# Deeper table ring, piecewise loading of the first-layer weights, and one more feature moved from the one-hot path to the gather path

A Trainium2 kernel in raw Bass, reviewed for correctness before it was run.

## The reference

~~~python
import numpy as np
import jax
import jax.numpy as jnp
def _softmax(x, axis=-1):
    return jax.nn.softmax(x, axis=axis)
def _gelu(x):
    return jax.nn.gelu(x, approximate=True)
def _silu(x):
    return jax.nn.silu(x)
def _sigmoid(x):
    return jax.nn.sigmoid(x)
def _layernorm(x, axis=-1, eps=1e-05):
    m = jnp.mean(x, axis=axis, keepdims=True)
    v = jnp.var(x, axis=axis, keepdims=True)
    return (x - m) / jnp.sqrt(v + eps)
def _scatter_add(tgt, idx, src, axis=0):
    return tgt.at[idx].add(src)
def _segment_sum(src, seg, n):
    return jax.ops.segment_sum(src, seg, n)
kernel_name = 'mk_dlrm_tower_d1_rec_r8_5a60a1'
def setup_inputs(seed: int=0):
    np.random.seed(seed)
    _w = jnp.asarray
    def _rec_inputs():
        import jax
        import jax.numpy as jnp
        _tk = jax.random.key(seed)
        ids = jnp.stack([jax.random.randint(jax.random.fold_in(_tk, 200 + f), (512,), 0, v, jnp.int32) for f, v in enumerate([1250, 12500, 1000, 1000, 1250, 1250, 1000, 1000, 1000, 12500, 125000, 12500, 1250, 12500, 12500, 12500, 1250, 12500, 12500, 1000, 1250, 1000, 1250, 1000, 1250, 1000])], axis=1)
        tbl_0 = 0.05 * jax.random.normal(jax.random.fold_in(_tk, 500 + 0), (1250, 128), jnp.float32)
        tbl_1 = 0.05 * jax.random.normal(jax.random.fold_in(_tk, 500 + 1), (12500, 128), jnp.float32)
        tbl_2 = 0.05 * jax.random.normal(jax.random.fold_in(_tk, 500 + 2), (1000, 128), jnp.float32)
        tbl_3 = 0.05 * jax.random.normal(jax.random.fold_in(_tk, 500 + 3), (1000, 128), jnp.float32)
        tbl_4 = 0.05 * jax.random.normal(jax.random.fold_in(_tk, 500 + 4), (1250, 128), jnp.float32)
        tbl_5 = 0.05 * jax.random.normal(jax.random.fold_in(_tk, 500 + 5), (1250, 128), jnp.float32)
        tbl_6 = 0.05 * jax.random.normal(jax.random.fold_in(_tk, 500 + 6), (1000, 128), jnp.float32)
        tbl_7 = 0.05 * jax.random.normal(jax.random.fold_in(_tk, 500 + 7), (1000, 128), jnp.float32)
        tbl_8 = 0.05 * jax.random.normal(jax.random.fold_in(_tk, 500 + 8), (1000, 128), jnp.float32)
        tbl_9 = 0.05 * jax.random.normal(jax.random.fold_in(_tk, 500 + 9), (12500, 128), jnp.float32)
        tbl_10 = 0.05 * jax.random.normal(jax.random.fold_in(_tk, 500 + 10), (125000, 128), jnp.float32)
        tbl_11 = 0.05 * jax.random.normal(jax.random.fold_in(_tk, 500 + 11), (12500, 128), jnp.float32)
        tbl_12 = 0.05 * jax.random.normal(jax.random.fold_in(_tk, 500 + 12), (1250, 128), jnp.float32)
        tbl_13 = 0.05 * jax.random.normal(jax.random.fold_in(_tk, 500 + 13), (12500, 128), jnp.float32)
        tbl_14 = 0.05 * jax.random.normal(jax.random.fold_in(_tk, 500 + 14), (12500, 128), jnp.float32)
        tbl_15 = 0.05 * jax.random.normal(jax.random.fold_in(_tk, 500 + 15), (12500, 128), jnp.float32)
        tbl_16 = 0.05 * jax.random.normal(jax.random.fold_in(_tk, 500 + 16), (1250, 128), jnp.float32)
        tbl_17 = 0.05 * jax.random.normal(jax.random.fold_in(_tk, 500 + 17), (12500, 128), jnp.float32)
        tbl_18 = 0.05 * jax.random.normal(jax.random.fold_in(_tk, 500 + 18), (12500, 128), jnp.float32)
        tbl_19 = 0.05 * jax.random.normal(jax.random.fold_in(_tk, 500 + 19), (1000, 128), jnp.float32)
        tbl_20 = 0.05 * jax.random.normal(jax.random.fold_in(_tk, 500 + 20), (1250, 128), jnp.float32)
        tbl_21 = 0.05 * jax.random.normal(jax.random.fold_in(_tk, 500 + 21), (1000, 128), jnp.float32)
        tbl_22 = 0.05 * jax.random.normal(jax.random.fold_in(_tk, 500 + 22), (1250, 128), jnp.float32)
        tbl_23 = 0.05 * jax.random.normal(jax.random.fold_in(_tk, 500 + 23), (1000, 128), jnp.float32)
        tbl_24 = 0.05 * jax.random.normal(jax.random.fold_in(_tk, 500 + 24), (1250, 128), jnp.float32)
        tbl_25 = 0.05 * jax.random.normal(jax.random.fold_in(_tk, 500 + 25), (1000, 128), jnp.float32)
        _rk = jax.random.fold_in(_tk, 7)
        r_dense_proj = -0.000520686 + 1.00062 * jax.random.normal(jax.random.fold_in(_rk, 101), (512, 128), jnp.float32)
        W_top1 = 0.0405887 * jax.random.normal(jax.random.fold_in(_tk, 801), (607, 512), jnp.float32)
        W_top2 = 0.0441942 * jax.random.normal(jax.random.fold_in(_tk, 802), (512, 256), jnp.float32)
        W_top3 = 0.0625 * jax.random.normal(jax.random.fold_in(_tk, 803), (256, 1), jnp.float32)
        b_top1 = jnp.zeros((512,), jnp.float32)
        b_top2 = jnp.zeros((256,), jnp.float32)
        return (r_dense_proj, ids, tbl_0, tbl_1, tbl_2, tbl_3, tbl_4, tbl_5, tbl_6, tbl_7, tbl_8, tbl_9, tbl_10, tbl_11, tbl_12, tbl_13, tbl_14, tbl_15, tbl_16, tbl_17, tbl_18, tbl_19, tbl_20, tbl_21, tbl_22, tbl_23, tbl_24, tbl_25, W_top1, b_top1, W_top2, b_top2, W_top3)
    r_dense_proj, ids, tbl_0, tbl_1, tbl_2, tbl_3, tbl_4, tbl_5, tbl_6, tbl_7, tbl_8, tbl_9, tbl_10, tbl_11, tbl_12, tbl_13, tbl_14, tbl_15, tbl_16, tbl_17, tbl_18, tbl_19, tbl_20, tbl_21, tbl_22, tbl_23, tbl_24, tbl_25, W_top1, b_top1, W_top2, b_top2, W_top3 = _rec_inputs()
    def _L0_rec_setup():
        import jax, jax.numpy as jnp
        import numpy as np
        key = jax.random.key(seed)
        k1, k2 = jax.random.split(key)
        B, N_SPARSE, D = (2048, 26, 128)
        dense_proj = jax.random.normal(k1, (B, D), dtype=jnp.float32)
        sparse_embs = jax.random.normal(k2, (B, N_SPARSE, D), dtype=jnp.float32)
        return {'dense_proj': dense_proj, 'sparse_embs': sparse_embs}
    _L0_rec_all = _L0_rec_setup()
    _L0_rec_in = {k: v for k, v in _L0_rec_all.items() if k in ()}
    del _L0_rec_all
    return {'r_dense_proj': r_dense_proj, 'ids': ids, 'tbl_0': tbl_0, 'tbl_1': tbl_1, 'tbl_2': tbl_2, 'tbl_3': tbl_3, 'tbl_4': tbl_4, 'tbl_5': tbl_5, 'tbl_6': tbl_6, 'tbl_7': tbl_7, 'tbl_8': tbl_8, 'tbl_9': tbl_9, 'tbl_10': tbl_10, 'tbl_11': tbl_11, 'tbl_12': tbl_12, 'tbl_13': tbl_13, 'tbl_14': tbl_14, 'tbl_15': tbl_15, 'tbl_16': tbl_16, 'tbl_17': tbl_17, 'tbl_18': tbl_18, 'tbl_19': tbl_19, 'tbl_20': tbl_20, 'tbl_21': tbl_21, 'tbl_22': tbl_22, 'tbl_23': tbl_23, 'tbl_24': tbl_24, 'tbl_25': tbl_25, 'W_top1': W_top1, 'b_top1': b_top1, 'W_top2': W_top2, 'b_top2': b_top2, 'W_top3': W_top3}
def reference(r_dense_proj, ids, tbl_0, tbl_1, tbl_2, tbl_3, tbl_4, tbl_5, tbl_6, tbl_7, tbl_8, tbl_9, tbl_10, tbl_11, tbl_12, tbl_13, tbl_14, tbl_15, tbl_16, tbl_17, tbl_18, tbl_19, tbl_20, tbl_21, tbl_22, tbl_23, tbl_24, tbl_25, W_top1, b_top1, W_top2, b_top2, W_top3):
    import jax
    import jax.numpy as jnp
    def _L0_rec_ref(dense_proj, sparse_embs):
        import jax, jax.numpy as jnp
        import numpy as np
        all_vecs = jnp.concatenate([dense_proj[:, None, :], sparse_embs], axis=1)
        n = all_vecs.shape[1]
        interactions = jnp.einsum('bnd,bmd->bnm', all_vecs, all_vecs)
        rows, cols = np.triu_indices(n, k=1)
        interact_flat = interactions[:, rows, cols]
        return jnp.concatenate([dense_proj, interact_flat], axis=1)
    e = jnp.stack([tbl_0[ids[:, 0]], tbl_1[ids[:, 1]], tbl_2[ids[:, 2]], tbl_3[ids[:, 3]], tbl_4[ids[:, 4]], tbl_5[ids[:, 5]], tbl_6[ids[:, 6]], tbl_7[ids[:, 7]], tbl_8[ids[:, 8]], tbl_9[ids[:, 9]], tbl_10[ids[:, 10]], tbl_11[ids[:, 11]], tbl_12[ids[:, 12]], tbl_13[ids[:, 13]], tbl_14[ids[:, 14]], tbl_15[ids[:, 15]], tbl_16[ids[:, 16]], tbl_17[ids[:, 17]], tbl_18[ids[:, 18]], tbl_19[ids[:, 19]], tbl_20[ids[:, 20]], tbl_21[ids[:, 21]], tbl_22[ids[:, 22]], tbl_23[ids[:, 23]], tbl_24[ids[:, 24]], tbl_25[ids[:, 25]]], axis=1)
    z = _L0_rec_ref(r_dense_proj, e)
    z = z.reshape(z.shape[0], -1)
    h = jnp.concatenate([z, r_dense_proj], axis=1)
    h = jnp.maximum(h @ W_top1 + b_top1, 0.0)
    h = jnp.maximum(h @ W_top2 + b_top2, 0.0)
    y = h @ W_top3
    return y
_drawn_inputs = setup_inputs
def setup_inputs(seed=0):
    import zlib
    import numpy as np
    out = dict(_drawn_inputs(seed))
    spreads = {'b_top1': (0.0, 0.1), 'b_top2': (0.0, 0.1)}
    factors = {}
    for name, (base, spread) in spreads.items():
        noise = np.random.default_rng([zlib.crc32(name.encode()), seed]).standard_normal(out[name].shape)
        drawn = base * np.exp(spread * noise) if base else spread * noise
        out[name] = jnp.asarray(drawn.astype(out[name].dtype))
    for name, factor in factors.items():
        out[name] = (out[name] * factor).astype(out[name].dtype)
    return out
~~~

## The kernel before

This version passed the check below.

~~~python
from contextlib import ExitStack
import concourse.bass as bass
from concourse import mybir
F32 = mybir.dt.float32
F32R = mybir.dt.float32r
I32 = mybir.dt.int32
ALU = mybir.AluOpType
ACT = mybir.ActivationFunctionType
P = 128
TILES = 4
D = 128
FEATURES = 26
VECS = FEATURES + 1
NPAIRS = VECS * (VECS - 1) // 2
S = 4
QUAD = P // S
COLS = VECS - 1
GPB = 4
PAIRS = 4
GROUPS = 2 * GPB
PAIR_Q = GROUPS * S
HID1, HID2 = 512, 256
BATCHES = [[0, 1, 4, 5], [9, 10, 11, 12], [13, 14, 15, 16], [17, 18, 19, 20], [22, 24]]
ONEHOT = [f for f in range(FEATURES) if not any(f in b for b in BATCHES)]
NB = len(BATCHES)
NH = len(ONEHOT)
GSLOTS = 8
ACT_HOT = 1
HP, HK = 125, 4
KT = -(-COLS // S)
CWIDTH = [min(KT, COLS - KT * c) for c in range(S)]
ONE_ROW = VECS
def order_of_work():
    out = [("dense",)]
    feeds = [("batch", t, i) for t in range(TILES) for i in range(NB)]
    gathers = 0
    for o in range(NH):
        out.append(("onehot", o))
        while feeds and gathers + len(BATCHES[feeds[0][2]]) <= 4 * o + 3:
            gathers += len(BATCHES[feeds[0][2]])
            out.append(feeds.pop(0))
    for t in range(TILES):
        mlp = [("l1", t - 1), ("h1t", t - 1), ("l2", t - 1)] if t else []
        own = [f for f in feeds if f[1] == t]
        feeds = [f for f in feeds if f[1] > t]
        for f in own:
            out.append(f)
        for u in range(PAIRS):
            if u == PAIRS - 1 and feeds and t + 1 < TILES - 1:
                out.append(feeds.pop(0))
            out.append(("gram", t, u))
            if u < PAIRS - 1 and feeds:
                out.append(feeds.pop(0))
            if mlp:
                out.append(mlp.pop(0))
                if u == 0 and feeds:
                    out.append(feeds.pop(0))
    t = TILES - 1
    out += [("l1", t), ("h1t", t), ("l2", t)]
    return out
STEPS = order_of_work()
FILLS = [s for s in STEPS if s[0] in ("dense", "onehot", "batch")]
FILL_OF = {s: i for i, s in enumerate(FILLS)}
LAST_FILL = [max(i for i, s in enumerate(FILLS) if s[0] != "batch" or s[1] == t) for t in range(TILES)]
LAST_HOT = FILL_OF[("onehot", NH - 1)]
BY_DVE = [i > LAST_HOT and i % 2 == 0 for i in range(len(FILLS))]
W1_STEPS = [("onehot", o) for o in range(2, NH)] + [("gram", 0, u) for u in range(PAIRS)]
W1_AFTER = {step: [k for k in range(KT) if k * len(W1_STEPS) // KT == i] for i, step in enumerate(W1_STEPS)}
def build(nc, ins, out):
    tables = [ins[f"tbl_{f}"] for f in range(FEATURES)]
    W1, W2 = ins["W_top1"], ins["W_top2"]
    assert all(tables[f].shape[0] == HP * 2 * HK for f in ONEHOT)
    with ExitStack() as ctx:
        def sb(name, shape, dt):
            return ctx.enter_context(nc.sbuf_tensor(name, shape, dt))
        def sem(name):
            return ctx.enter_context(nc.semaphore(name))
        vec = sb("vec", [P, TILES, P, QUAD], F32)
        gathered = sb("gathered", [P, GSLOTS, 4, D], F32)
        dense = sb("dense", [P, TILES, D], F32)
        ids_sb = sb("ids_sb", [P, TILES, FEATURES], I32)
        ident = sb("ident", [P, P], F32)
        row_id_i = sb("row_id_i", [P, 2 * HK], I32)
        row_id = sb("row_id", [P, 2 * HK], F32)
        minus_row_id = sb("minus_row_id", [P, 2 * HK], F32)
        one_col = sb("one_col", [P, 1], F32)
        tab_raw = sb("tab_raw", [P, 2, 2 * HK * D], F32)
        ids_bc = sb("ids_bc", [P, 2, TILES * P], I32)
        tab_hi = sb("tab_hi", [P, 2, HK, D], F32R)
        tab_lo = sb("tab_lo", [P, 2, HK, D], F32R)
        hot = sb("hot", [P, 2, HK, TILES * P], F32R)
        w1_raw = sb("w1_raw", [P, KT, HID1], F32)
        w1_hi = sb("w1_hi", [P, KT, HID1], F32R)
        w1_lo = sb("w1_lo", [P, KT, HID1], F32R)
        w1_dense = sb("w1_dense", [P, HID1], F32)
        w1_second = sb("w1_second", [P, HID1], F32)
        w2_sb = sb("w2_sb", [P, 4, HID2], F32)
        b2_sb = sb("b2_sb", [1, HID2], F32)
        ones = sb("ones", [1, P], F32)
        w3_bc = sb("w3_bc", [P, HID2], F32)
        prod = sb("prod", [P, 2, KT, PAIR_Q], F32)
        prod_hi = sb("prod_hi", [P, 2, KT, P], F32R)
        prod_lo = sb("prod_lo", [P, 2, KT, P], F32R)
        h1 = sb("h1", [P, HID1], F32)
        h1t = sb("h1t", [P, 4, P], F32)
        y = sb("y", [P, TILES], F32)
        fill_ps = ctx.enter_context(nc.psum_tensor("fill_ps", [P, 2, 512], F32))
        gram_ps = ctx.enter_context(nc.psum_tensor("gram_ps", [P, 2, 2, 512], F32))
        mlp_ps = ctx.enter_context(nc.psum_tensor("mlp_ps", [P, 512], F32))
        h1t_ps = ctx.enter_context(nc.psum_tensor("h1t_ps", [P, 4, P], F32))
        ids_landed = sem("ids_landed")
        dense_landed = sem("dense_landed")
        w1_landed = sem("w1_landed")
        dense_w1_landed = sem("dense_w1_landed")
        w2_landed = sem("w2_landed")
        w3_landed = sem("w3_landed")
        table_landed = [sem(f"table_landed{i}") for i in range(2)]
        bc_landed = [sem(f"bc_landed{i}") for i in range(2)]
        batch_landed = [sem(f"batch_landed{i}") for i in range(GSLOTS)]
        ident_zeroed = sem("ident_zeroed")
        ident_made = sem("ident_made")
        row_ids_made = sem("row_ids_made")
        row_ids_cast = sem("row_ids_cast")
        pads_zeroed = sem("pads_zeroed")
        prod_zeroed = sem("prod_zeroed")
        ones_row_set = sem("ones_row_set")
        ones_set = sem("ones_set")
        tab_hi_made = sem("tab_hi_made")
        tab_lo_made = sem("tab_lo_made")
        distance_made = sem("distance_made")
        hot_made_act = sem("hot_made_act")
        hot_made_dve = sem("hot_made_dve")
        first_half_used = sem("first_half_used")
        fill_made = sem("fill_made")
        fill_copied_act = sem("fill_copied_act")
        fill_copied_dve = sem("fill_copied_dve")
        gram_made = sem("gram_made")
        packed_act = sem("packed_act")
        packed_dve = sem("packed_dve")
        prod_hi_made = sem("prod_hi_made")
        prod_lo_made = sem("prod_lo_made")
        w1_summed = sem("w1_summed")
        w1_hi_made = sem("w1_hi_made")
        w1_lo_made = sem("w1_lo_made")
        l1_made = sem("l1_made")
        h1_made = sem("h1_made")
        h1t_made = sem("h1t_made")
        h1t_copied = sem("h1t_copied")
        l2_made = sem("l2_made")
        y_made = sem("y_made")
        out_written = sem("out_written")
        def fill_copy(copy, step, bank):
            src = fill_ps[:, bank, :]
            if step[0] == "onehot":
                return copy(vec[:, :, :, ONEHOT[step[1]] + 1], src.rearrange("p (q t) -> p t q", t=TILES))
            if step[0] == "dense":
                return copy(vec[:, :, :, 0], src.rearrange("p (t q) -> p t q", t=TILES))
            fs = BATCHES[step[2]]
            n, first, by = len(fs), fs[0] + 1, fs[1] - fs[0]
            slots = vec[:, step[1], :, :]
            if all(b - a == by for a, b in zip(fs, fs[1:])):
                return copy(slots[:, :, first:fs[-1] + 2:by].rearrange("p q n -> p n q"),
                            src[:, 0:n * P].rearrange("p (n q) -> p n q", n=n))
            gap = fs[2] - fs[0]
            assert by == 1 and fs == [fs[0], fs[0] + 1, fs[0] + gap, fs[0] + gap + 1]
            return copy(slots[:, :, first:first + 2 * gap].rearrange("p q (a n) -> p a n q", a=2)[:, :, 0:2, :],
                        src.rearrange("p (a n q) -> p a n q", a=2, n=2))
        def wait_copied(eng, i):
            n = sum(BY_DVE[:i + 1])
            eng.wait_ge(fill_copied_act, i + 1 - n)
            if n:
                eng.wait_ge(fill_copied_dve, n)
        def wait_half_used(eng, o, h):
            if h == 0:
                eng.wait_ge(first_half_used, o + 1)
            else:
                eng.wait_ge(fill_made, FILL_OF[("onehot", o)] + 1)
        def pack(copy, i, quadrants):
            for s in quadrants:
                own = gram_ps[QUAD * s:QUAD * s + VECS, i % 2, :, 0:GPB * S * COLS] \
                    .rearrange("p b (g a) -> p b g a", g=GPB)
                to = prod[:, i % 2, :, :].rearrange("p j (b g s) -> p b g j s", b=2, s=S)
                for c in range(S):
                    m = s * COLS + KT * c
                    last = copy(to[QUAD * c:QUAD * c + VECS, :, :, 0:CWIDTH[c], s],
                                own[:, :, :, m:m + CWIDTH[c]])
            return last
        block = ctx.enter_context(nc.Block())
        @block.sync
        def _(sp):
            def load_table(o):
                f = ONEHOT[o]
                if o >= 2:
                    sp.wait_ge(hot_made_dve, 2 * (o - 1))
                    sp.wait_ge(hot_made_act, 2 * (o - 1))
                sp.dma_start(ids_bc[:, o % 2, :], ins["ids_t"][f:f + 1, :].to_broadcast([P, TILES * P])) \
                    .then_inc(bc_landed[o % 2], 16)
                if o >= 2:
                    sp.wait_ge(tab_lo_made, 2 * (o - 1))
                src = tables[f].rearrange("(p k) d -> p (k d)", p=HP)
                for a, b in ((0, 112), (112, HP)):
                    sp.dma_start(tab_raw[a:b, o % 2, :], src[a:b, :]).then_inc(table_landed[o % 2], 16)
            sp.dma_start(ids_sb[:], ins["ids"].rearrange("(q t) f -> q t f", t=TILES)).then_inc(ids_landed, 16)
            load_table(0)
            sp.dma_start(dense[:], ins["r_dense_proj"].rearrange("(q t) d -> q t d", t=TILES)) \
                .then_inc(dense_landed, 16)
            load_table(1)
            load_table(2)
            sp.dma_start(w1_dense[:], W1[0:D, :]).then_inc(dense_w1_landed, 16)
            sp.dma_start(w1_second[:], W1[D + NPAIRS:D + NPAIRS + D, :]).then_inc(dense_w1_landed, 16)
            load_table(3)
            sp.dma_start(w1_raw[:], ins["w1_pairs"].rearrange("k p n -> p k n")).then_inc(w1_landed, 16)
            load_table(4)
            sp.dma_start(w2_sb[:], W2.rearrange("(k p) n -> p k n", p=P)).then_inc(w2_landed, 16)
            sp.dma_start(b2_sb[:], ins["b_top2"].rearrange("(a n) -> a n", a=1)).then_inc(w2_landed, 16)
            sp.dma_start(w3_bc[:], ins["W_top3"].rearrange("n o -> o n").to_broadcast([P, HID2])) \
                .then_inc(w3_landed, 16)
            for o in range(5, NH):
                load_table(o)
            sp.wait_ge(y_made, TILES)
            sp.dma_start(out.rearrange("(q t) o -> q (t o)", t=TILES), y[:]).then_inc(out_written, 16)
            sp.wait_ge(out_written, 16)
        @block.gpsimd
        def _(pool):
            nc.gpsimd.memset(ident[:], 0.0).then_inc(ident_zeroed, 1)
            nc.gpsimd.iota(row_id_i[:], pattern=[[1, 2 * HK]], base=0, channel_multiplier=2 * HK) \
                .then_inc(row_ids_made, 1)
            pool.wait_ge(ident_zeroed, 1)
            nc.gpsimd.affine_select(out=ident[:], in_=ident[:], compare_op=ALU.not_equal, fill=1.0, base=0,
                                    pattern=[[-1, P]], channel_multiplier=1).then_inc(ident_made, 1)
            nc.gpsimd.memset(prod[:], 0.0).then_inc(prod_zeroed, 1)
            pool.wait_ge(ids_landed, 16)
            for t in range(TILES):
                for i in range(NB):
                    n = t * NB + i
                    if n >= GSLOTS:
                        old = n - GSLOTS
                        pool.wait_ge(fill_made, FILL_OF[("batch", old // NB, old % NB)] + 1)
                    for j, f in enumerate(BATCHES[i]):
                        pool.indirect_dma_start(
                            out=gathered[:, n % GSLOTS, j, :], out_offset=None, in_=tables[f],
                            in_offset=bass.IndirectOffsetOnAxis(ap=ids_sb[:, t, f:f + 1], axis=0),
                        ).then_inc(batch_landed[n % GSLOTS], 16)
        @block.scalar
        def _(act):
            def half_table(o, h):
                c = 2 * o + h
                act.wait_ge(row_ids_cast, 2)
                act.wait_ge(bc_landed[o % 2], 16 * (o // 2 + 1))
                if o >= 1:
                    wait_half_used(act, o - 1, h)
                for j in range(ACT_HOT):
                    k = HK * h + j
                    nc.scalar.activation(hot[0:HP, h, j, :], ids_bc[0:HP, o % 2, :], ACT.Abs,
                                         bias=minus_row_id[0:HP, k:k + 1]).then_inc(distance_made, 1)
                act.wait_ge(table_landed[o % 2], 32 * (o // 2 + 1))
                src = tab_raw[0:HP, o % 2, h * HK * D:(h + 1) * HK * D].rearrange("p (k d) -> p k d", d=D)
                nc.scalar.copy(tab_hi[0:HP, h, :, :], src).then_inc(tab_hi_made, 1)
                act.wait_ge(distance_made, ACT_HOT * (c + 1))
                act.wait_ge(ones_set, 2)
                for j in range(ACT_HOT):
                    last = nc.scalar.activation(hot[0:HP, h, j, :], hot[0:HP, h, j, :].bitcast(F32), ACT.Relu,
                                                bias=one_col[0:HP, :], scale=-1.0)
                last.then_inc(hot_made_act, 1)
            half_table(0, 0)
            half_table(0, 1)
            for step in STEPS:
                kind = step[0]
                if kind in ("dense", "onehot", "batch"):
                    if kind == "onehot" and step[1] + 1 < NH:
                        half_table(step[1] + 1, 0)
                    i = FILL_OF[step]
                    if not BY_DVE[i]:
                        act.wait_ge(fill_made, i + 1)
                        act.wait_ge(pads_zeroed, 1)
                        fill_copy(nc.scalar.copy, step, i % 2).then_inc(fill_copied_act, 1)
                    if kind == "onehot" and step[1] + 1 < NH:
                        half_table(step[1] + 1, 1)
                elif kind == "gram":
                    _, t, u = step
                    i = PAIRS * t + u
                    act.wait_ge(gram_made, i + 1)
                    if i == 0:
                        act.wait_ge(ones_row_set, 1)
                    if i >= 2:
                        act.wait_ge(prod_lo_made, i - 1)
                        act.wait_ge(prod_hi_made, i - 1)
                    pack(nc.scalar.copy, i, (0, 1)).then_inc(packed_act, 1)
                    act.wait_ge(packed_act, i + 1)
                    act.wait_ge(packed_dve, i + 1)
                    if t >= 2:
                        act.wait_ge(l1_made, t - 1)
                    nc.scalar.copy(prod_hi[:, t % 2, :, PAIR_Q * u:PAIR_Q * (u + 1)], prod[:, i % 2, :, :]) \
                        .then_inc(prod_hi_made, 1)
                elif kind == "l1":
                    t = step[1]
                    act.wait_ge(l1_made, t + 1)
                    if t >= 1:
                        act.wait_ge(h1t_made, t)
                    nc.scalar.activation(h1[:], mlp_ps[:], ACT.Relu).then_inc(h1_made, 1)
                elif kind == "h1t":
                    t = step[1]
                    act.wait_ge(h1t_made, t + 1)
                    if t >= 1:
                        act.wait_ge(l2_made, t)
                    nc.scalar.copy(h1t[:], h1t_ps[:]).then_inc(h1t_copied, 1)
                for k in W1_AFTER.get(step, ()):
                    act.wait_ge(w1_landed, 16)
                    nc.scalar.copy(w1_hi[:, k, :], w1_raw[:, k, :]).then_inc(w1_hi_made, 1)
        @block.vector
        def _(dve):
            nc.vector.memset(ones[:], 1.0).then_inc(ones_set, 1)
            nc.vector.memset(one_col[:], 1.0).then_inc(ones_set, 1)
            dve.wait_ge(row_ids_made, 1)
            nc.vector.tensor_copy(row_id[:], row_id_i[:]).then_inc(row_ids_cast, 1)
            nc.vector.tensor_scalar(minus_row_id[:], row_id_i[:], -1.0, None, ALU.mult).then_inc(row_ids_cast, 1)
            nc.vector.memset(vec[:, :, :, VECS:QUAD], 0.0).then_inc(pads_zeroed, 1)
            dve.wait_ge(prod_zeroed, 1)
            nc.vector.memset(prod[0:QUAD, :, 0, :], 1.0).then_inc(ones_row_set, 1)
            dve.wait_ge(row_ids_cast, 2)
            def half_table(o, h):
                c = 2 * o + h
                dve.wait_ge(bc_landed[o % 2], 16 * (o // 2 + 1))
                if o >= 1:
                    wait_half_used(dve, o - 1, h)
                for j in range(ACT_HOT, HK):
                    k = HK * h + j
                    last = nc.vector.tensor_scalar(hot[0:HP, h, j, :], ids_bc[0:HP, o % 2, :],
                                                   row_id[0:HP, k:k + 1], None, ALU.is_equal)
                last.then_inc(hot_made_dve, 1)
                dve.wait_ge(tab_hi_made, c + 1)
                src = tab_raw[0:HP, o % 2, h * HK * D:(h + 1) * HK * D].rearrange("p (k d) -> p k d", d=D)
                nc.vector.tensor_tensor(tab_lo[0:HP, h, :, :], src, tab_hi[0:HP, h, :, :].bitcast(F32),
                                        ALU.subtract).then_inc(tab_lo_made, 1)
            half_table(0, 0)
            half_table(0, 1)
            for step in STEPS:
                kind = step[0]
                if kind in ("dense", "onehot", "batch"):
                    if kind == "onehot" and step[1] + 1 < NH:
                        half_table(step[1] + 1, 0)
                        half_table(step[1] + 1, 1)
                    i = FILL_OF[step]
                    if BY_DVE[i]:
                        dve.wait_ge(fill_made, i + 1)
                        fill_copy(nc.vector.tensor_copy, step, i % 2).then_inc(fill_copied_dve, 1)
                    if kind == "onehot" and step[1] == NH - 1:
                        dve.wait_ge(dense_w1_landed, 32)
                        nc.vector.tensor_tensor(w1_dense[:], w1_dense[:], w1_second[:], ALU.add) \
                            .then_inc(w1_summed, 1)
                elif kind == "gram":
                    _, t, u = step
                    i = PAIRS * t + u
                    dve.wait_ge(gram_made, i + 1)
                    if i == 0:
                        dve.wait_ge(ones_row_set, 1)
                    if i >= 2:
                        dve.wait_ge(prod_hi_made, i - 1)
                        dve.wait_ge(prod_lo_made, i - 1)
                    pack(nc.vector.tensor_copy, i, (2, 3)).then_inc(packed_dve, 1)
                    dve.wait_ge(prod_hi_made, i + 1)
                    if t >= 2:
                        dve.wait_ge(l1_made, t - 1)
                    cols = slice(PAIR_Q * u, PAIR_Q * (u + 1))
                    nc.vector.tensor_tensor(prod_lo[:, t % 2, :, cols], prod[:, i % 2, :, :],
                                            prod_hi[:, t % 2, :, cols].bitcast(F32), ALU.subtract) \
                        .then_inc(prod_lo_made, 1)
                elif kind == "l2":
                    t = step[1]
                    dve.wait_ge(l2_made, t + 1)
                    if t == 0:
                        dve.wait_ge(w3_landed, 16)
                    nc.vector.scalar_tensor_tensor(out=mlp_ps[:, 0:HID2], in0=mlp_ps[:, 0:HID2], scalar=0.0,
                                                   in1=w3_bc[:], op0=ALU.max, op1=ALU.mult,
                                                   accum_out=y[:, t:t + 1]).then_inc(y_made, 1)
                for k in W1_AFTER.get(step, ()):
                    dve.wait_ge(w1_hi_made, k + 1)
                    nc.vector.tensor_tensor(w1_lo[:, k, :], w1_raw[:, k, :], w1_hi[:, k, :].bitcast(F32),
                                            ALU.subtract).then_inc(w1_lo_made, 1)
        @block.tensor
        def _(pe):
            for step in STEPS:
                kind = step[0]
                if kind in ("dense", "onehot", "batch"):
                    i = FILL_OF[step]
                    if i >= 2:
                        wait_copied(pe, i - 2)
                    if kind == "onehot":
                        o = step[1]
                        for h in range(2):
                            c = 2 * o + h
                            pe.wait_ge(hot_made_dve, c + 1)
                            pe.wait_ge(hot_made_act, c + 1)
                            pe.wait_ge(tab_lo_made, c + 1)
                            for j in range(HK):
                                nc.tensor.matmul(fill_ps[:, i % 2, :], tab_hi[0:HP, h, j, :], hot[0:HP, h, j, :],
                                                 start=(h == 0 and j == 0), stop=False)
                                last = nc.tensor.matmul(fill_ps[:, i % 2, :], tab_lo[0:HP, h, j, :],
                                                        hot[0:HP, h, j, :], start=False,
                                                        stop=(h == 1 and j == HK - 1))
                            last.then_inc(first_half_used if h == 0 else fill_made, 1)
                        continue
                    if kind == "dense":
                        pe.wait_ge(ident_made, 1)
                        pe.wait_ge(dense_landed, 16)
                        vectors = [dense[:, t, :] for t in range(TILES)]
                    else:
                        n, size = step[1] * NB + step[2], len(BATCHES[step[2]])
                        pe.wait_ge(batch_landed[n % GSLOTS],
                                   16 * sum(len(BATCHES[k % NB]) for k in range(n % GSLOTS, n + 1, GSLOTS)))
                        vectors = [gathered[:, n % GSLOTS, j, :] for j in range(size)]
                    for j, v in enumerate(vectors):
                        last = nc.tensor.transpose(fill_ps[:, i % 2, j * P:(j + 1) * P], v, ident[:])
                    last.then_inc(fill_made, 1)
                elif kind == "gram":
                    _, t, u = step
                    i = PAIRS * t + u
                    if u == 0:
                        wait_copied(pe, LAST_FILL[t])
                    if i == 0:
                        pe.wait_ge(pads_zeroed, 1)
                    if i >= 2:
                        pe.wait_ge(packed_act, i - 1)
                        pe.wait_ge(packed_dve, i - 1)
                    for g in range(GROUPS):
                        q0 = PAIR_Q * u + S * g
                        b, gb = g // GPB, g % GPB
                        last = nc.tensor.matmul(gram_ps[:, i % 2, b, gb * S * COLS:(gb + 1) * S * COLS],
                                                vec[:, t, q0:q0 + S, :].rearrange("p q n -> p (q n)"),
                                                vec[:, t, q0:q0 + S, 0:COLS], start=True, stop=True)
                    last.then_inc(gram_made, 1)
                elif kind == "l1":
                    t = step[1]
                    pe.wait_ge(w1_summed, 1)
                    if t >= 1:
                        pe.wait_ge(y_made, t)
                    nc.tensor.matmul(mlp_ps[:], vec[:, t, :, 0], w1_dense[:], start=True, stop=False)
                    pe.wait_ge(w1_lo_made, KT)
                    pe.wait_ge(prod_lo_made, PAIRS * (t + 1))
                    for k in range(KT):
                        hi, lo = prod_hi[:, t % 2, k, :], prod_lo[:, t % 2, k, :]
                        nc.tensor.matmul(mlp_ps[:], hi, w1_hi[:, k, :], start=False, stop=False)
                        nc.tensor.matmul(mlp_ps[:], hi, w1_lo[:, k, :], start=False, stop=False)
                        last = nc.tensor.matmul(mlp_ps[:], lo, w1_hi[:, k, :], start=False, stop=(k == KT - 1))
                    last.then_inc(l1_made, 1)
                elif kind == "h1t":
                    t = step[1]
                    pe.wait_ge(h1_made, t + 1)
                    if t >= 1:
                        pe.wait_ge(h1t_copied, t)
                    for k in range(4):
                        last = nc.tensor.transpose(h1t_ps[:, k, :], h1[:, k * P:(k + 1) * P], ident[:])
                    last.then_inc(h1t_made, 1)
                elif kind == "l2":
                    t = step[1]
                    o = mlp_ps[:, 0:HID2]
                    pe.wait_ge(w2_landed, 32)
                    pe.wait_ge(ones_set, 1)
                    pe.wait_ge(h1_made, t + 1)
                    nc.tensor.matmul(o, ones[:], b2_sb[:], start=True, stop=False)
                    pe.wait_ge(h1t_copied, t + 1)
                    for k in range(4):
                        last = nc.tensor.matmul(o, h1t[:, k, :], w2_sb[:, k, :], start=False, stop=(k == 3))
                    last.then_inc(l2_made, 1)
def pair_rows(np, w1, b1):
    laid = np.zeros((KT, P, w1.shape[1]), w1.dtype)
    row = D
    for m in range(VECS):
        for n in range(m + 1, VECS):
            laid[m % KT, QUAD * (m // KT) + n] = w1[row]
            row += 1
    laid[0, ONE_ROW] = b1
    return laid
def kernel(**inputs):
    import numpy as np
    import concourse.bacc as bacc
    from concourse.bass_utils import run_bass_kernel_spmd as run
    nc = bacc.Bacc("TRN2", target_bir_lowering=False, num_devices=1)
    arrays, aps = {}, {}
    laid_out = {name: np.ascontiguousarray(a) for name, a in inputs.items()}
    laid_out["ids_t"] = np.ascontiguousarray(laid_out["ids"].T)
    laid_out["w1_pairs"] = pair_rows(np, laid_out["W_top1"], laid_out["b_top1"])
    for name, a in laid_out.items():
        arrays[f"in_{name}"] = a
        aps[name] = nc.dram_tensor(f"in_{name}", a.shape, mybir.dt.from_np(a.dtype), kind="ExternalInput").ap()
    out = nc.dram_tensor("out_y", (TILES * P, 1), F32, kind="ExternalOutput").ap()
    build(nc, aps, out)
    r = run(nc, [arrays], core_ids=[0])
    return r.results[0]["out_y"]
~~~

## The change

The kernel fetches embeddings by two routes: one-hot matmuls over small tables, and indirect gathers followed by transposes. Feature 23 moves from the first route to the second by joining the last gather batch, so seven one-hot tables remain. The ring holding raw tables and broadcast ids grows from two slots to three, so that loads run further ahead. The pair weights of the first layer now arrive as seven pieces, each with its own semaphore, loaded between the later tables instead of as one large transfer.

~~~diff
--- before.py
+++ after.py
@@ -19,12 +19,13 @@
 PAIRS = 4
 GROUPS = 2 * GPB
 PAIR_Q = GROUPS * S
 HID1, HID2 = 512, 256
-BATCHES = [[0, 1, 4, 5], [9, 10, 11, 12], [13, 14, 15, 16], [17, 18, 19, 20], [22, 24]]
+BATCHES = [[0, 1, 4, 5], [9, 10, 11, 12], [13, 14, 15, 16], [17, 18, 19, 20], [22, 23, 24]]
 ONEHOT = [f for f in range(FEATURES) if not any(f in b for b in BATCHES)]
 NB = len(BATCHES)
 NH = len(ONEHOT)
+TSLOTS = 3
 GSLOTS = 8
 ACT_HOT = 1
 HP, HK = 125, 4
 KT = -(-COLS // S)
@@ -65,8 +66,9 @@
 LAST_HOT = FILL_OF[("onehot", NH - 1)]
 BY_DVE = [i > LAST_HOT and i % 2 == 0 for i in range(len(FILLS))]
 W1_STEPS = [("onehot", o) for o in range(2, NH)] + [("gram", 0, u) for u in range(PAIRS)]
 W1_AFTER = {step: [k for k in range(KT) if k * len(W1_STEPS) // KT == i] for i, step in enumerate(W1_STEPS)}
+W1_LOADS = {o: [k for k in range(KT) if k * (NH - 3) // KT == o - 3] for o in range(3, NH)}
 def build(nc, ins, out):
     tables = [ins[f"tbl_{f}"] for f in range(FEATURES)]
     W1, W2 = ins["W_top1"], ins["W_top2"]
     assert all(tables[f].shape[0] == HP * 2 * HK for f in ONEHOT)
@@ -83,10 +85,10 @@
         row_id_i = sb("row_id_i", [P, 2 * HK], I32)
         row_id = sb("row_id", [P, 2 * HK], F32)
         minus_row_id = sb("minus_row_id", [P, 2 * HK], F32)
         one_col = sb("one_col", [P, 1], F32)
-        tab_raw = sb("tab_raw", [P, 2, 2 * HK * D], F32)
-        ids_bc = sb("ids_bc", [P, 2, TILES * P], I32)
+        tab_raw = sb("tab_raw", [P, TSLOTS, 2 * HK * D], F32)
+        ids_bc = sb("ids_bc", [P, TSLOTS, TILES * P], I32)
         tab_hi = sb("tab_hi", [P, 2, HK, D], F32R)
         tab_lo = sb("tab_lo", [P, 2, HK, D], F32R)
         hot = sb("hot", [P, 2, HK, TILES * P], F32R)
         w1_raw = sb("w1_raw", [P, KT, HID1], F32)
@@ -109,14 +111,14 @@
         mlp_ps = ctx.enter_context(nc.psum_tensor("mlp_ps", [P, 512], F32))
         h1t_ps = ctx.enter_context(nc.psum_tensor("h1t_ps", [P, 4, P], F32))
         ids_landed = sem("ids_landed")
         dense_landed = sem("dense_landed")
-        w1_landed = sem("w1_landed")
+        w1_landed = [sem(f"w1_landed{k}") for k in range(KT)]
         dense_w1_landed = sem("dense_w1_landed")
         w2_landed = sem("w2_landed")
         w3_landed = sem("w3_landed")
-        table_landed = [sem(f"table_landed{i}") for i in range(2)]
-        bc_landed = [sem(f"bc_landed{i}") for i in range(2)]
+        table_landed = [sem(f"table_landed{i}") for i in range(TSLOTS)]
+        bc_landed = [sem(f"bc_landed{i}") for i in range(TSLOTS)]
         batch_landed = [sem(f"batch_landed{i}") for i in range(GSLOTS)]
         ident_zeroed = sem("ident_zeroed")
         ident_made = sem("ident_made")
         row_ids_made = sem("row_ids_made")
@@ -189,35 +191,34 @@
         @block.sync
         def _(sp):
             def load_table(o):
                 f = ONEHOT[o]
-                if o >= 2:
-                    sp.wait_ge(hot_made_dve, 2 * (o - 1))
-                    sp.wait_ge(hot_made_act, 2 * (o - 1))
-                sp.dma_start(ids_bc[:, o % 2, :], ins["ids_t"][f:f + 1, :].to_broadcast([P, TILES * P])) \
-                    .then_inc(bc_landed[o % 2], 16)
-                if o >= 2:
-                    sp.wait_ge(tab_lo_made, 2 * (o - 1))
+                if o >= TSLOTS:
+                    sp.wait_ge(hot_made_dve, 2 * (o - TSLOTS + 1))
+                    sp.wait_ge(hot_made_act, 2 * (o - TSLOTS + 1))
+                sp.dma_start(ids_bc[:, o % TSLOTS, :], ins["ids_t"][f:f + 1, :].to_broadcast([P, TILES * P])) \
+                    .then_inc(bc_landed[o % TSLOTS], 16)
+                if o >= TSLOTS:
+                    sp.wait_ge(tab_lo_made, 2 * (o - TSLOTS + 1))
                 src = tables[f].rearrange("(p k) d -> p (k d)", p=HP)
                 for a, b in ((0, 112), (112, HP)):
-                    sp.dma_start(tab_raw[a:b, o % 2, :], src[a:b, :]).then_inc(table_landed[o % 2], 16)
+                    sp.dma_start(tab_raw[a:b, o % TSLOTS, :], src[a:b, :]).then_inc(table_landed[o % TSLOTS], 16)
             sp.dma_start(ids_sb[:], ins["ids"].rearrange("(q t) f -> q t f", t=TILES)).then_inc(ids_landed, 16)
             load_table(0)
             sp.dma_start(dense[:], ins["r_dense_proj"].rearrange("(q t) d -> q t d", t=TILES)) \
                 .then_inc(dense_landed, 16)
             load_table(1)
             load_table(2)
             sp.dma_start(w1_dense[:], W1[0:D, :]).then_inc(dense_w1_landed, 16)
             sp.dma_start(w1_second[:], W1[D + NPAIRS:D + NPAIRS + D, :]).then_inc(dense_w1_landed, 16)
-            load_table(3)
-            sp.dma_start(w1_raw[:], ins["w1_pairs"].rearrange("k p n -> p k n")).then_inc(w1_landed, 16)
-            load_table(4)
+            for o in range(3, NH):
+                load_table(o)
+                for k in W1_LOADS[o]:
+                    sp.dma_start(w1_raw[:, k, :], ins["w1_pairs"][k]).then_inc(w1_landed[k], 16)
             sp.dma_start(w2_sb[:], W2.rearrange("(k p) n -> p k n", p=P)).then_inc(w2_landed, 16)
             sp.dma_start(b2_sb[:], ins["b_top2"].rearrange("(a n) -> a n", a=1)).then_inc(w2_landed, 16)
             sp.dma_start(w3_bc[:], ins["W_top3"].rearrange("n o -> o n").to_broadcast([P, HID2])) \
                 .then_inc(w3_landed, 16)
-            for o in range(5, NH):
-                load_table(o)
             sp.wait_ge(y_made, TILES)
             sp.dma_start(out.rearrange("(q t) o -> q (t o)", t=TILES), y[:]).then_inc(out_written, 16)
             sp.wait_ge(out_written, 16)
         @block.gpsimd
@@ -245,17 +246,17 @@
         def _(act):
             def half_table(o, h):
                 c = 2 * o + h
                 act.wait_ge(row_ids_cast, 2)
-                act.wait_ge(bc_landed[o % 2], 16 * (o // 2 + 1))
+                act.wait_ge(bc_landed[o % TSLOTS], 16 * (o // TSLOTS + 1))
                 if o >= 1:
                     wait_half_used(act, o - 1, h)
                 for j in range(ACT_HOT):
                     k = HK * h + j
-                    nc.scalar.activation(hot[0:HP, h, j, :], ids_bc[0:HP, o % 2, :], ACT.Abs,
+                    nc.scalar.activation(hot[0:HP, h, j, :], ids_bc[0:HP, o % TSLOTS, :], ACT.Abs,
                                          bias=minus_row_id[0:HP, k:k + 1]).then_inc(distance_made, 1)
-                act.wait_ge(table_landed[o % 2], 32 * (o // 2 + 1))
-                src = tab_raw[0:HP, o % 2, h * HK * D:(h + 1) * HK * D].rearrange("p (k d) -> p k d", d=D)
+                act.wait_ge(table_landed[o % TSLOTS], 32 * (o // TSLOTS + 1))
+                src = tab_raw[0:HP, o % TSLOTS, h * HK * D:(h + 1) * HK * D].rearrange("p (k d) -> p k d", d=D)
                 nc.scalar.copy(tab_hi[0:HP, h, :, :], src).then_inc(tab_hi_made, 1)
                 act.wait_ge(distance_made, ACT_HOT * (c + 1))
                 act.wait_ge(ones_set, 2)
                 for j in range(ACT_HOT):
@@ -304,9 +305,9 @@
                     if t >= 1:
                         act.wait_ge(l2_made, t)
                     nc.scalar.copy(h1t[:], h1t_ps[:]).then_inc(h1t_copied, 1)
                 for k in W1_AFTER.get(step, ()):
-                    act.wait_ge(w1_landed, 16)
+                    act.wait_ge(w1_landed[k], 16)
                     nc.scalar.copy(w1_hi[:, k, :], w1_raw[:, k, :]).then_inc(w1_hi_made, 1)
         @block.vector
         def _(dve):
             nc.vector.memset(ones[:], 1.0).then_inc(ones_set, 1)
@@ -319,18 +320,18 @@
             nc.vector.memset(prod[0:QUAD, :, 0, :], 1.0).then_inc(ones_row_set, 1)
             dve.wait_ge(row_ids_cast, 2)
             def half_table(o, h):
                 c = 2 * o + h
-                dve.wait_ge(bc_landed[o % 2], 16 * (o // 2 + 1))
+                dve.wait_ge(bc_landed[o % TSLOTS], 16 * (o // TSLOTS + 1))
                 if o >= 1:
                     wait_half_used(dve, o - 1, h)
                 for j in range(ACT_HOT, HK):
                     k = HK * h + j
-                    last = nc.vector.tensor_scalar(hot[0:HP, h, j, :], ids_bc[0:HP, o % 2, :],
+                    last = nc.vector.tensor_scalar(hot[0:HP, h, j, :], ids_bc[0:HP, o % TSLOTS, :],
                                                    row_id[0:HP, k:k + 1], None, ALU.is_equal)
                 last.then_inc(hot_made_dve, 1)
                 dve.wait_ge(tab_hi_made, c + 1)
-                src = tab_raw[0:HP, o % 2, h * HK * D:(h + 1) * HK * D].rearrange("p (k d) -> p k d", d=D)
+                src = tab_raw[0:HP, o % TSLOTS, h * HK * D:(h + 1) * HK * D].rearrange("p (k d) -> p k d", d=D)
                 nc.vector.tensor_tensor(tab_lo[0:HP, h, :, :], src, tab_hi[0:HP, h, :, :].bitcast(F32),
                                         ALU.subtract).then_inc(tab_lo_made, 1)
             half_table(0, 0)
             half_table(0, 1)
~~~

## The check

The check is the build for the chip, then a run in the instruction-level simulator with its race detector on. The run must end, and the outputs must be finite and agree with the reference within bounds. The ways it can end:

A. it passes
B. a data race: two accesses to the same memory (SBUF, PSUM or DRAM) that nothing orders, a PSUM bank conflict among them
C. a semaphore race: a wait that different increments can meet, or an increment or clear that is not ordered with a wait and can change what the wait sees
D. deadlock or hang: instructions wait on each other for ever, whether the build finds the cycle, the simulator stops, or the run times out
E. NaN or inf turns up in an output or on the way
F. wrong values: finite, but they differ from the reference by more than the check allows
G. a read of memory that was never written or still holds another tile's data, or an access out of bounds
H. the build refuses the kernel: no space, an operand or instruction that the hardware rules do not allow, or a check of the builder such as low-precision accumulation
I. the chip stops the program with an error

## The review, before the run

**Ring of three slots.** The queue on sync writes `ids_bc[:, o % TSLOTS, :]` and `tab_raw[a:b, o % TSLOTS, :]`; ScalarE and VectorE read them.
- For table 3, which reuses slot 0, `sp.wait_ge(hot_made_dve, 2 * (o - TSLOTS + 1))` asks for 2. That is both halves of table 0. Table 6 asks for 8, which is both halves of table 3.
- ScalarE's Abs pass reads `ids_bc` before `hot_made_act`, and ScalarE waits on `distance_made` in between.
- `tab_raw` is guarded by `tab_lo_made` at the same count. VectorE reaches it only after `tab_hi_made`, so ScalarE's read is covered.

**Landing semaphores.** Slot 0 serves tables 0, 3 and 6. The waits `16 * (o // TSLOTS + 1)` give 16, 32 and 48, and the table waits give 32, 64 and 96 with two DMAs per table. A later increment on a slot is issued only after every waiter of the earlier use has passed, so no wait can be met by the wrong DMA.

**Weight pieces.** With `NH` = 7, `W1_LOADS` is {3: [0,1], 4: [2,3], 5: [4,5], 6: [6]}. All seven pieces are issued once.
- `W1_STEPS` has nine entries, so `W1_AFTER` places k = 0..3 after one-hot steps 2..5 and k = 4..6 after gram (0,0)..(0,2).
- ScalarE waits `w1_landed[k]` for its own piece. VectorE reads `w1_raw[:, k, :]` only after `w1_hi_made` k+1. The ascending order keeps those counts exact, and `w1_lo_made` reaches `KT`.

**Deadlock.** The tightest case is ScalarE waiting for piece 0 at the end of one-hot step 2.
- That piece follows table 3 on the queue, and table 3 needs only table 0 consumed.
- Piece 2, wanted at step 4, follows table 4, which needs table 1 consumed. Piece 6 follows table 6, which needs table 3 consumed.
- Each of these was done at least one step earlier. The W2, b2 and w3 loads now come last, and their first consumer is `l2`.

**Reordered fills.** There are 28 fills: dense is 0, and the one-hots are 1, 2, 4, 6, 8, 11 and 13. `LAST_HOT` is 13.
- VectorE takes the even fills from 14. PE's `wait_copied(pe, i - 2)` derives its counts from the same `BY_DVE` list. Gram 0 asks for 14 ScalarE copies, and gram 1 for 16 ScalarE and 2 VectorE copies; both totals are met.
- Every copy that PE waits for stands earlier in `STEPS`.
- Unordered copies into one `vec` tile by the two copying engines hit different columns, as in the earlier version.

**Three-feature batch.** `[22, 23, 24]` has equal steps, so the first branch writes columns 23:26 from `src[:, 0:384]`. Three transposes write exactly those 384 PSUM columns. The batch size also feeds the sum in the `batch_landed` wait, so the gather count follows. Gather slot reuse still waits for the fill eight batches back.

**PSUM.** Fill banks alternate with `i % 2`, and a rewrite waits for the copy two fills back. The eight banks in use do not change.

**Shapes.** The remaining one-hot features 2, 3, 6, 7, 8, 21 and 25 all have 1000 rows, so the assert holds. `ins["w1_pairs"][k]` is [128, 512], matching `w1_raw[:, k, :]`. `pair_rows` is untouched.

**Space.** The tensors add up to about 202,000 bytes per partition, about 6 KiB more than before. The Trainium skill's SBUF page gives roughly 208 KiB usable after the descriptor scratch, which is 212,992 bytes. That leaves over 10 KB. The 58 declared semaphores are below the 256 on the core, of which some are reserved.

**Numerics.** Feature 23 now passes through a float32 gather and transpose rather than the split one-hot product. This is no less accurate.

The place that deserves the least trust is the SBUF total, because it would exceed a 192 KiB limit. After that comes the interleaving of table and weight loads on the one sync queue, which the counts above close.

A 92%, B 2%, C 1%, D 1%, E 0.5%, F 1%, G 0.5%, H 1.5%, I 0.5%

Forecast: A.

## The result

The version passed the check.

## Which parts matter

Each of these was run through the same check:

- the change without its part at lines 117 to 202 (from `table_landed = [sem(f"table_landed{i}") for i in range(2)]`) of the kernel before: was refused by the build ("IndexError: list index out of range /   line 488, in kernel: build(nc, aps, out) /   line 245, in build: @block.scalar")

## Why

The evidence is one pass of the full change and one run with a part left out. The rest is read from the code.

**The ring and its semaphores belong together.** The run without the part at lines 117 to 202 was refused with "IndexError: list index out of range", reached from `@block.scalar`. The semaphore lists then had two entries and `load_table` on sync kept `o % 2`, while ScalarE still used `bc_landed[o % TSLOTS]`. Table 2 is the first to index entry 2. This is a Python error while the kernel is built. It shows that list length and index must change together, and nothing about finer count errors.

**Slot reuse.** Table 3 is the first to reuse slot 0. `sp.wait_ge(hot_made_dve, 2 * (o - TSLOTS + 1))` and its ScalarE twin then ask for 2, both halves of table 0, so both readers of `ids_bc` are done. `tab_raw` waits for `tab_lo_made` 2. VectorE reads `tab_raw` after `tab_hi_made`, so ScalarE's read is behind that count too. With `2 * (o - TSLOTS)` table 3 would wait for 0, and nothing would order its write after slot 0's readers (not run).

**Landing counts.** Slot 0 serves tables 0, 3 and 6, and `16 * (o // TSLOTS + 1)` gives 16, 32 and 48. Had the divisor stayed 2, table 2 would ask for 32 on slot 2. In code order the holder is `load_table(5)` on sync, which brings the second 16 but first waits for table 2 to be consumed. The waiters, both engines in `half_table(2, 0)`, would wait for sync and sync for them (not run).

**Weight pieces.** With `NH` = 7, pieces 0 and 1 follow table 3, 2 and 3 follow table 4, 4 and 5 follow table 5, and 6 follows table 6. ScalarE wants piece 0 at the end of one-hot step 2. By then it has run both halves of table 3, so sync has issued that table. No blocking wait stands between it and the pieces.

The same holds later. Pieces 1, 2 and 3 are wanted at steps 3, 4 and 5, pieces 4 to 6 at the first three grams. The table in front of each piece has landed by then.

Each piece has its own semaphore in `act.wait_ge(w1_landed[k], 16)`. One shared semaphore with that wait could be met by partial counts of several pieces. The Trainium skill's page "DMA: Bandwidth & Descriptors" describes this for transfers in flight together (not run).

**Fill order.** There are 28 fills, with one-hots at 1, 2, 4, 6, 8, 11 and 13. VectorE copies the even fills from 14 on. Before the first gram of tile 1, `wait_copied` ends at fill 17 and asks for 16 ScalarE and 2 VectorE copies. `BY_DVE`, `LAST_FILL` and `FILL_OF` are all derived from `STEPS`, so they moved with `BATCHES`.

**The three-feature batch.** `[22, 23, 24]` has equal steps, so the first branch writes columns 23 to 25 from `src[:, 0:n * P]`, 384 columns, exactly what three transposes write. The gather wait sums `len(BATCHES[k % NB])`, so the third gather is counted.

**Space.** The tensors come to 202,004 bytes per partition, against 195,860 before. The pass shows that this fits.

**Not settled.** The runs do not test the batch change, the `W1_LOADS` schedule or the per-piece semaphores apart from the rest. Nothing shows whether the deeper ring or the pieces save time.

## On a chip

The pass shows one simulated schedule to be free of reported races and right in value; no chip run or timing is shown, so the gain from loading further ahead is open. The DMA waits for full totals, 16 per weight piece and 32 per pair of table transfers, agree with the landing rule on the DMA page, but real arrival order on a chip was not exercised.

## The review in hindsight

The forecast was right. The deciding steps were the slot counts, where "table 3, which reuses slot 0" asks for 2, and the landing counts 16, 32 and 48. With these went the remark that a later increment on a slot is issued only after the earlier waiters have passed. The account of pieces 0, 2 and 6 under **Deadlock** then addressed the danger that the new interleaving brought.

Two closures were thinner than the rest. "Every copy that PE waits for stands earlier in `STEPS`" is stated without the trace, though the counts given for the first grams of tiles 0 and 1 agree with it. The deadlock paragraph says the tables were consumed "at least one step earlier" without pointing at `half_table(step[1] + 1, 0)`, the line that places that work in the preceding one-hot step for every table after the first.

Naming the SBUF total as the least trusted place was reasonable. The change lifts the sum above 196,608 bytes, so a 192 KiB limit would refuse it; the 208 KiB figure allows it, and the pass agrees.

## What to carry to other kernels

When a ring gains a slot, check together the list lengths, every index by modulo, every divisor in a landing count and every release count. Leaving two-entry lists under a three-way index stopped the build here. When a large load is cut into pieces on a queue that also carries blocking waits, find for each piece the waits in front of it, and show that each can be met without the consumer having that piece. Give each piece in flight its own semaphore, as the Trainium skill's DMA page advises, or wait for the full total of all transfers that share one.
